# A change to a kernel

A Trainium2 kernel in Tile for eight cores. Each change is traced through the code before it is run; then its result is given, and at the end why.

## The inputs

From the reference program:

~~~python
kernel_name = 'mk_adaln_ffn_d2_seqx_r4_0bfec2'
~~~

The reference program's inputs, by name, type and shape, before any split over the cores:

~~~text
x: bfloat16 [64, 64, 1024]
cond_128: bfloat16 [64, 128]
fside_S_0: bfloat16 [64]
L0_cond_weight: bfloat16 [64, 16, 9]
L0_cond_c_weight: bfloat16 [64, 128]
L0_ffn_base_w: bfloat16 [1024, 1024]
L0_ffn_base_b: bfloat16 [1024]
L0_ffn_A: bfloat16 [64, 1024]
L0_ffn_B: bfloat16 [16, 1024, 64]
L0_ffn_router_w: bfloat16 [16, 1024]
L1_cond_W0: bfloat16 [128, 128]
L1_cond_b0: bfloat16 [128]
L1_cond_W1: bfloat16 [128, 128]
L1_cond_b1: bfloat16 [128]
L1_cond_W2: bfloat16 [128, 8]
L1_cond_b2: bfloat16 [8]
L1_cond_weight: bfloat16 [8, 64, 64, 1]
L1_cond_bias_k: bfloat16 [8, 64]
L1_ffn_base_W: bfloat16 [1024, 1024]
L1_ffn_gate_W: bfloat16 [28, 1024]
L1_ffn_lora_A: bfloat16 [28, 8, 1024]
L1_ffn_lora_B: bfloat16 [28, 1024, 8]
~~~

## The kernel

This version passes the check below.

~~~python
from concourse import bass, mybir
from concourse.libnrt import PhysicalAddress, get_dma_mask_from_physical, logical_to_physical_core_id
BF = mybir.dt.bfloat16
F32 = mybir.dt.float32
ALU = mybir.AluOpType
ACT = mybir.ActivationFunctionType
AX = mybir.AxisListType
CORES = ("core_a", "core_b", "hbm")
def input_shard_spec():
    return {
        "x": (CORES, None, None),
        "cond_128": (CORES, None),
        "L0_ffn_base_w": (CORES, None),
        "L0_ffn_A": (CORES, None),
        "L0_ffn_router_w": (CORES, None),
        "L0_ffn_B": (CORES, None, None),
        "L1_ffn_base_W": (CORES, None),
        "L1_ffn_gate_W": (None, CORES),
        "L1_ffn_lora_A": (None, None, CORES),
        "L1_ffn_lora_B": (None, CORES, None),
    }
def kernel(tc, ins, outs):
    nc = tc.nc
    out = outs[0]
    NT = 4
    with (
        nc.allow_low_precision("bf16 activations"),
        nc.allow_non_contiguous_dma("small strided loads"),
        tc.tile_pool(name="const", bufs=1) as cp,
        tc.tile_pool(name="work", bufs=2) as wp,
        tc.tile_pool(name="dr", bufs=2, space=bass.MemoryType.DRAM) as dp,
        tc.tile_pool(name="acc", bufs=4, space=bass.MemoryType.PSUM) as accp,
        tc.tile_pool(name="tp", bufs=2, space=bass.MemoryType.PSUM) as tpp,
        tc.tile_pool(name="sm", bufs=2, space=bass.MemoryType.PSUM) as smp,
    ):
        def acc():
            return accp.tile([128, 512], F32, tag="acc", name="acc")
        def tpb():
            return tpp.tile([128, 1024], BF, tag="tp", name="tpb")
        def sm():
            return smp.tile([128, 512], F32, tag="sm", name="smp")
        def accb():
            return accp.tile([128, 1024], BF, tag="acc", name="accb")
        def ct(shape, dt, name):
            return cp.tile(shape, dt, name=name, tag=name)
        xp = [ct([128, 1032], BF, f"xp{t}") for t in range(NT)]
        cw = ct([64, 144], BF, "cw")
        cwp = ct([64, 23, 16], BF, "cwp")
        nw = cp.tile([128, 1024], BF, name="nw", tag="n2k", bufs=4)
        nar = cp.tile([10, 1024], BF, name="nar", tag="n2k", bufs=4)
        nB = cp.tile([128, 2, 512], BF, name="nB", tag="n2k", bufs=4)
        nW = cp.tile([128, 1024], BF, name="nW", tag="n2k", bufs=4)
        nla = ct([112, 2, 128], BF, "nla")
        ng_ = ct([28, 128], BF, "ng")
        nlb = ct([28, 1024], BF, "nlb")
        nlT = ct([128, 8, 28], BF, "nlT")
        cnat = ct([8, 128], BF, "cnat")
        ccw = ct([64, 128], BF, "ccw")
        fsb = ct([128, 64], BF, "fsb")
        w0 = ct([128, 128], BF, "w0")
        w1 = ct([128, 128], BF, "w1")
        w2 = ct([128, 8], BF, "w2")
        b0 = ct([128, 1], BF, "b0")
        b1 = ct([128, 1], BF, "b1")
        b2 = ct([8, 8], BF, "b2")
        bk = ct([8, 64], BF, "bk")
        wd = ct([128, 4, 64], BF, "wd")
        wd2 = ct([128, 4, 2, 64], BF, "wd2")
        bbb = ct([128, 1024], BF, "bbb")
        T = ct([128, 2, 8, 64], BF, "T")
        ident = ct([128, 128], BF, "ident")
        i64 = ct([128, 64], BF, "i64")
        m16 = ct([128, 16], BF, "m16")
        mg8 = ct([128, 8], BF, "mg8")
        sel = ct([8, 4, 2, 64], BF, "sel")
        Sx = [ct([128, 8, 130], BF, f"Sx{t}") for t in range(NT)]
        BD = ct([128, 4, 128], BF, "BD")
        wz = ct([128, 128], BF, "wz")
        dum = ct([1, 8], BF, "dum")
        W1 = ct([128, 8, 1104], BF, "W1")
        W2 = ct([128, 8, 1024], BF, "W2")
        W3 = ct([128, 8, 1532], BF, "W3")
        S1 = ct([128, 1104], BF, "S1")
        S2 = ct([128, 1024], BF, "S2")
        S3 = ct([128, 1532], BF, "S3")
        OG = [ct([128, 7, 1024], BF, f"OG{t}") for t in range(NT)]
        ots = [ct([128, 1024], BF, f"ot{t}") for t in range(NT)]
        st = {}
        E = mybir.EngineType
        with tc.collective(
            replica_groups=[list(range(8))],
            shared_outs=[W1[:], W2[:], W3[:], *[o[:] for o in OG]],
            sems=17,
        ) as cc, tc.manual_schedule(engines={E.PE, E.DVE, E.Activation, E.Pool, E.SP}):
            xf = ins["x"].rearrange("n c l -> (n c) l")
            la = ins["L1_ffn_lora_A"].rearrange("e r d -> (e r) d")
            def ldx(eng, t):
                eng.dma_start(out=xp[t][:, 4:1028], in_=xf[t * 128:(t + 1) * 128, :])
            nc.sync.dma_start(out=nw[:], in_=ins["L0_ffn_base_w"][:, :])
            nc.sync.dma_start(out=nar[0:8, :], in_=ins["L0_ffn_A"][:, :])
            ldx(nc.sync, 0)
            nc.sync.dma_start(out=nar[8:10, :], in_=ins["L0_ffn_router_w"][:, :])
            nc.sync.dma_start(out=cw[:], in_=ins["L0_cond_weight"].rearrange("o c k -> o (c k)"))
            ldx(nc.sync, 1)
            nc.sync.dma_start(out=w0[:], in_=ins["L1_cond_W0"][:, :])
            nc.sync.dma_start(out=b0[:], in_=ins["L1_cond_b0"][:].unsqueeze(1))
            ldx(nc.sync, 2)
            nc.sync.dma_start(
                out=nB[:], in_=ins["L0_ffn_B"].rearrange("e (p i) r -> p e (i r)", i=8))
            nc.sync.dma_start(out=w1[:], in_=ins["L1_cond_W1"][:, :])
            nc.sync.dma_start(out=b1[:], in_=ins["L1_cond_b1"][:].unsqueeze(1))
            ldx(nc.sync, 3)
            nc.gpsimd.memset(ident[:], 0.0)
            nc.gpsimd.affine_select(
                out=ident[:], in_=ident[:], compare_op=ALU.not_equal, fill=1.0, base=0,
                pattern=[[-1, 128]], channel_multiplier=1)
            nc.gpsimd.dma_start(out=cnat[:], in_=ins["cond_128"][:, :])
            nc.gpsimd.dma_start(out=ccw[:], in_=ins["L0_cond_c_weight"][:, :])
            nc.gpsimd.dma_start(out=fsb[:], in_=ins["fside_S_0"][:].partition_broadcast(128))
            nc.gpsimd.dma_start(out=w2[:], in_=ins["L1_cond_W2"][:, :])
            nc.gpsimd.dma_start(out=b2[:], in_=ins["L1_cond_b2"][:].partition_broadcast(8))
            nc.gpsimd.dma_start(out=bk[:], in_=ins["L1_cond_bias_k"][:, :])
            nc.vector.memset(wz[:], 0.0)
            nc.vector.memset(dum[:], 0.0)
            nc.vector.memset(cwp[:], 0.0)
            for t in range(NT):
                nc.vector.memset(xp[t][:, 0:4], 0.0)
                nc.vector.memset(xp[t][:, 1028:1032], 0.0)
            nc.vector.memset(BD[:], 0.0)
            nc.vector.tensor_tensor(out=i64[:], in0=ident[:, 0:64], in1=ident[:, 64:128], op=ALU.add)
            nc.vector.reduce_sum(out=m16[:], in_=ident[:].rearrange("p (g c) -> p c g", c=16), axis=AX.X)
            nc.vector.reduce_sum(out=mg8[:], in_=ident[:].rearrange("p (g c) -> p g c", c=16), axis=AX.X)
            nc.scalar.activation(out=dum[:], in_=dum[:], func=ACT.Gelu)
            nc.gpsimd.memset(sel[:], 1.0)
            nc.gpsimd.affine_select(
                out=sel[:], in_=sel[:], compare_op=ALU.is_equal, fill=0.0, base=0,
                pattern=[[-2, 4], [-1, 2], [0, 64]], channel_multiplier=1)
            nc.gpsimd.memset(S3[96:128, 1276:1532], 0.0)
            pz = sm()
            for i in range(26):
                nc.tensor.matmul(pz[:, 0:128], lhsT=wz[:], rhs=wz[:], start=True, stop=True)
            nwv = nw[:].rearrange("o (j p) -> o p j", p=8)
            narv = nar[:].rearrange("o (j p) -> o p j", p=8)
            S1v = S1[:].rearrange("j (p f) -> j p f", p=8)
            p1 = [accb(), accb()]
            for p in range(8):
                nc.tensor.transpose(p1[p // 4][:, p % 4 * 128:(p % 4 + 1) * 128], nwv[:, 7 - p, :], ident[:])
            p1b = tpb()
            for p in range(8):
                nc.tensor.transpose(p1b[:, p * 10:(p + 1) * 10], narv[:, 7 - p, :], ident[0:10, 0:10])
            nc.scalar.copy(out=S1v[:, 0:4, 0:128], in_=p1[0][:, 0:512].rearrange("j (p f) -> j p f", p=4))
            nc.vector.tensor_copy(out=S1v[:, 4:8, 0:128], in_=p1[1][:, 0:512].rearrange("j (p f) -> j p f", p=4))
            nc.vector.tensor_copy(out=S1v[:, :, 128:138], in_=p1b[:, 0:80].rearrange("j (p f) -> j p f", p=8))
            nc.vector.tensor_copy(out=cwp[:, 7:16, :], in_=cw[:].rearrange("o (c k) -> o k c", k=9))
            for h in range(2):
                lo, hi = h * 552, (h + 1) * 552
                inc = cc.remote_dma_broadcast_einops(
                    W1[:, :, lo:hi], S1[:, lo:hi], remote_sem=cc.sems[h], repeat="R p f -> S p R f")
                cc.wait_inc(cc.sems[h], inc, acquire=[W1[:, :, lo:hi]])
            nB2 = cp.tile([128, 8, 128], BF, name="nB2", tag="n2k", bufs=4)
            nc.gpsimd.tensor_copy(out=nB2[:].rearrange("p i (e r) -> p i e r", e=2),
                                  in_=nB[:].rearrange("p e (i r) -> p i e r", i=8))
            def toeplitz():
                pT = tpb()
                for u in range(16):
                    nc.tensor.transpose(
                        pT[:, u * 64:(u + 1) * 64], cwp[:, u:u + 8, :].rearrange("o u c -> o (u c)"), ident[0:64, 0:64])
                nc.vector.tensor_copy(out=T[:].rearrange("p b u o -> p (b u o)"), in_=pT[:])
            def late_loads():
                nc.gpsimd.dma_start(
                    out=wd[:], in_=ins["L1_cond_weight"].rearrange("(h k) o i u -> (k o) h (i u)", k=2))
                nc.gpsimd.dma_start(out=nW[:], in_=ins["L1_ffn_base_W"][:, :])
                nc.gpsimd.dma_start(out=nla[:], in_=la.rearrange("(q p) d -> p q d", q=2))
                nc.gpsimd.dma_start(out=ng_[:], in_=ins["L1_ffn_gate_W"][:, :])
                nc.gpsimd.dma_start(out=nlb[:], in_=ins["L1_ffn_lora_B"].rearrange("e o r -> e (o r)"))
                nc.gpsimd.dma_start(out=bbb[:], in_=ins["L0_ffn_base_b"][:].partition_broadcast(128))
            def shard2():
                p2 = accb()
                for i in range(8):
                    nc.tensor.transpose(p2[:, i * 128:(i + 1) * 128], nB2[:, i, :], ident[:])
                S2v = S2[:].rearrange("k (o i) -> k i o", i=8)
                p2v = p2[:].rearrange("k (i o) -> k i o", i=8)
                nc.scalar.mul(out=S2v, in_=p2v, mul=0.5)
                inc = cc.remote_dma_broadcast_einops(W2[:], S2[:], remote_sem=cc.sems[2], repeat="R p f -> S p R f")
                cc.wait_inc(cc.sems[2], inc, acquire=[W2[:]])
            def send_w3(k, lo, hi):
                inc = cc.remote_dma_broadcast_einops(
                    W3[:, :, lo:hi], S3[:, lo:hi], remote_sem=cc.sems[k], repeat="R p f -> S p R f")
                cc.wait_inc(cc.sems[k], inc, acquire=[W3[:, :, lo:hi]])
            def shard3a():
                p3 = tpb()
                for c in range(8):
                    nc.tensor.transpose(p3[:, c * 128:(c + 1) * 128], nW[:, c * 128:(c + 1) * 128], ident[:])
                nc.scalar.copy(out=S3[:, 0:1024], in_=p3[:])
                send_w3(3, 0, 1024)
            def shard3b():
                p3b = tpb()
                nlv = nlb[:].rearrange("e (o r) -> e r o", r=8)
                for r in range(8):
                    nc.tensor.transpose(p3b[:, 512 + r * 28:512 + (r + 1) * 28], nlv[:, r, :], ident[0:28, 0:28])
                for q in range(2):
                    nc.tensor.transpose(p3b[:, q * 112:(q + 1) * 112], nla[:, q, :], ident[0:112, 0:112])
                nc.tensor.transpose(p3b[:, 224:252], ng_[:], ident[0:28, 0:28])
                nc.vector.tensor_copy(out=nlT[:], in_=p3b[:, 512:736].rearrange("o (r e) -> o r e", r=8))
                nc.vector.tensor_copy(out=S3[:, 1024:1276], in_=p3b[:, 0:252])
            def shard3c():
                p3c = tpb()
                for q in range(2):
                    nc.tensor.transpose(
                        p3c[0:112, q * 128:(q + 1) * 128],
                        nlT[:, 4 * q:4 * q + 4, :].rearrange("o r e -> o (r e)"), ident[:])
                nc.vector.tensor_scalar_mul(out=S3[0:112, 1276:1532], in0=p3c[0:112, 0:256], scalar1=2.0)
                send_w3(4, 1024, 1532)
            cT = ct([128, 72], BF, "cT")
            ctxb = ct([128, 8, 64], F32, "ctxb")
            def ctx():
                pc = smp.tile([128, 1024], BF, tag="sm", name="pc")
                nc.tensor.transpose(pc[:, 0:8], cnat[:], ident[0:8, 0:8])
                nc.tensor.transpose(pc[:, 8:72], ccw[:], ident[0:64, 0:64])
                nc.vector.tensor_copy(out=cT[:], in_=pc[:, 0:72])
            def ctx2():
                px = acc()
                for n in range(8):
                    nc.tensor.matmul(px[:, n * 64:(n + 1) * 64], lhsT=cT[:, n:n + 1].broadcast_to([128, 128]), rhs=cT[:, 8:72], start=True, stop=True)
                nc.vector.tensor_tensor(
                    out=ctxb[:], in0=px[:].rearrange("p (n o) -> p n o", n=8),
                    in1=fsb[:].unsqueeze(1).broadcast_to([128, 8, 64]), op=ALU.add)
            def mlp(i):
                w, b = ((w0, b0), (w1, b1))[i]
                h = cT[:, 0:8] if i == 0 else st["h"]
                ph = sm()
                nc.tensor.matmul(ph[:, 0:8], lhsT=w[:], rhs=h, start=True, stop=True)
                hT_ = ct([128, 8], BF, f"hmlp{i}")
                nc.scalar.activation(out=hT_[:], in_=ph[:, 0:8], func=ACT.Gelu, bias=b[:])
                st["h"] = hT_[:]
            def att_l():
                pa = sm()
                nc.tensor.matmul(pa[0:8, 0:8], lhsT=st["h"], rhs=w2[:], start=True, stop=True)
                al = ct([8, 8], F32, "al")
                nc.vector.tensor_tensor(out=al[:], in0=pa[0:8, 0:8], in1=b2[:], op=ALU.add)
                am = ct([8, 1], F32, "am")
                nc.vector.reduce_max(out=am[:], in_=al[:], axis=AX.X)
                nc.vector.tensor_scalar_mul(out=am[:], in0=am[:], scalar1=-1.0)
                ae = ct([8, 8], F32, "ae")
                asum = ct([8, 1], F32, "asum")
                nc.scalar.activation(out=ae[:], in_=al[:], func=ACT.Exp, bias=am[:], accum_out=asum[:])
                st["ae"] = ae, asum
            def att_s():
                ae, asum = st["ae"]
                nc.vector.reciprocal(out=asum[:], in_=asum[:])
                att = ct([8, 8], BF, "att")
                nc.vector.tensor_scalar_mul(out=att[:], in0=ae[:], scalar1=asum[:])
                st["att"] = att
            aggb = ct([128, 8, 64], F32, "aggb")
            attT = ct([8, 8], BF, "attT")
            D = ct([128, 4, 8, 64], BF, "D")
            def att_t():
                pt = tpb()
                nc.tensor.transpose(pt[0:8, 0:8], st["att"][:], ident[0:8, 0:8])
                nc.vector.tensor_copy(out=attT[:], in_=pt[0:8, 0:8])
            def att_b():
                ps = sm()
                for c in range(4):
                    nc.tensor.matmul(ps[:, c * 8:(c + 1) * 8], lhsT=sel[:, c, :, :].rearrange("k h o -> k (h o)"),
                                     rhs=attT[:], start=True, stop=True)
                pb = acc()
                for n in range(8):
                    nc.tensor.matmul(pb[:, n * 64:(n + 1) * 64], lhsT=attT[:, n:n + 1].broadcast_to([8, 128]), rhs=bk[:], start=True, stop=True)
                attb = ct([128, 4, 8], BF, "attb")
                nc.vector.tensor_copy(out=attb[:], in_=ps[:, 0:32].rearrange("p (c n) -> p c n", c=4))
                nc.scalar.copy(out=aggb[:], in_=pb[:].rearrange("p (n o) -> p n o", n=8))
                st["attb"] = attb
            def mix_d(c):
                nc.gpsimd.tensor_tensor(
                    out=D[:, c, :, :], in0=i64[:].unsqueeze(1).broadcast_to([128, 8, 64]),
                    in1=st["attb"][:, c, :].unsqueeze(2).broadcast_to([128, 8, 64]), op=ALU.mult)
            def mix_w():
                pg = acc()
                for c in range(4):
                    nc.tensor.matmul(pg[:], lhsT=wd2[:, c, :, :].rearrange("p d i -> p (d i)"),
                                     rhs=D[:, c, :, :].rearrange("p n o -> p (n o)"), start=(c == 0), stop=(c == 3))
                pgv = pg[:].rearrange("p (t n o) -> p t n o", t=4, n=2)
                nc.vector.tensor_copy(out=BD[0:64, :, 0:64], in_=pgv[0:64, :, 0, :])
                nc.scalar.copy(out=BD[64:128, :, 64:128], in_=pgv[64:128, :, 1, :])
            xb = [xp[t][:, 4:1028] for t in range(NT)]
            def bias_x(t):
                nc.gpsimd.tensor_tensor(out=xb[t], in0=xb[t], in1=bbb[:], op=ALU.add)
            def copy(fast, dst, src):
                if fast:
                    nc.vector.tensor_copy(out=dst, in_=src)
                else:
                    nc.scalar.copy(out=dst, in_=src)
            hT = [ct([128, 8, 128], BF, f"hT{t}") for t in range(NT)]
            def conv_a(t):
                pq = accb()
                for q in range(8):
                    nc.tensor.transpose(pq[:, q * 128:(q + 1) * 128], xp[t][:, q:q + 1024:8], ident[:])
                xT = wp.tile([128, 8, 8, 16], BF, tag="xT", name="xT")
                pv = pq[:].rearrange("j (q n c) -> j q n c", q=8, n=8)
                xv = xT[:].rearrange("j n q c -> j q n c")
                ed = wp.tile([128, 8, 16], BF, tag="ed", name="ed")
                nc.vector.tensor_tensor(
                    out=ed[:], in0=xp[t][:, 1024:1032].unsqueeze(2).broadcast_to([128, 8, 16]),
                    in1=m16[:].unsqueeze(1).broadcast_to([128, 8, 16]), op=ALU.mult)
                copy(t == 0, xv, pv)
                st["xT", t] = xT
                st["ed", t] = ed
            def conv_b(t):
                xT = st["xT", t]
                pq2 = tpb()
                for n in range(8):
                    nc.tensor.transpose(
                        pq2[:, n * 128:(n + 1) * 128], xT[:, n, :, :].rearrange("j q c -> j (q c)"), ident[:])
                pe = sm()
                nc.tensor.matmul(pe[:, 0:8], lhsT=st["ed", t][:].rearrange("p q c -> p (q c)"), rhs=mg8[:],
                                 start=True, stop=True)
                pv2 = pq2[:].rearrange("p (n j) -> p n j", n=8)
                copy(t < 2, Sx[t][:, :, 0:128], pv2)
                nc.vector.tensor_copy(out=Sx[t][:, :, 128:129], in_=pe[:, 0:8].unsqueeze(2))
            def conv_mm(t):
                for n in range(2):
                    po = acc()
                    for g in range(4):
                        for b in range(2):
                            nc.tensor.matmul(
                                po[:, g * 128:(g + 1) * 128].rearrange("j (p o) -> j p o", p=8),
                                lhsT=Sx[t][:, 4 * n + g, b:b + 128],
                                rhs=T[:, b, :, 16 * g:16 * g + 16], start=(b == 0), stop=(b == 1))
                    nc.vector.tensor_tensor(
                        out=hT[t][:, :, n * 64:(n + 1) * 64].rearrange("j p (g o) -> j g p o", g=4),
                        in0=po[:].rearrange("j (g p o) -> j g p o", g=4, p=8),
                        in1=ctxb[:, 2 * t + n, :].rearrange("j (g o) -> j g o", g=4).unsqueeze(2)
                        .broadcast_to([128, 4, 8, 16]),
                        op=ALU.add)
            W1v = W1[:].rearrange("j r (p f) -> j r p f", p=8)
            x1 = [cp.tile([128, 1024], BF, name=f"x1{t}", tag="n2k", bufs=4) for t in range(NT)]
            yT = [ct([128, 8, 128], BF, f"yT{t}") for t in range(3)]
            def topk_gate(lg, n, eps, out):
                m8 = wp.tile([128, 8], F32, tag="m8", name="m8")
                nc.vector.max(out=m8[:], in_=lg)
                nm = wp.tile([128, 1], F32, tag="nm", name="nm")
                nc.vector.tensor_scalar_mul(out=nm[:], in0=m8[:, 0:1], scalar1=-1.0)
                E = wp.tile([128, n], F32, tag=f"E{n}", name="E")
                Z = wp.tile([128, 1], F32, tag="Z", name="Z")
                Ev = E[:].rearrange("p (a b) -> p a b", b=lg.shape[2]) if len(lg.shape) == 3 else E[:]
                nc.scalar.activation(out=Ev, in_=lg, func=ACT.Exp, bias=nm[:], accum_out=Z[:])
                s = wp.tile([128, 1], F32, tag="s", name="s")
                nc.vector.scalar_tensor_tensor(
                    out=out, in0=lg, scalar=m8[:, 1:2], in1=Ev, op0=ALU.is_ge, op1=ALU.mult, accum_out=s[:])
                if eps:
                    nc.vector.scalar_tensor_tensor(
                        out=s[:], in0=Z[:], scalar=eps, in1=s[:], op0=ALU.mult, op1=ALU.add)
                r = wp.tile([128, 1], F32, tag="r", name="r")
                nc.vector.reciprocal(out=r[:], in_=s[:])
                return r
            def logits0(t):
                ps0 = sm()
                pv = ps0[:, 0:80].rearrange("p (r f) -> p r f", r=8)
                for p in range(8):
                    nc.tensor.matmul(pv, lhsT=hT[t][:, p, :], rhs=W1v[:, :, p, 128:138],
                                     start=(p == 0), stop=(p == 7))
                hid = pv[:, :, 0:8]
                if t < 2:
                    Em = wp.tile([128, 16], F32, tag="Em16", name="Em")
                    r = topk_gate(pv[:, :, 8:10], 16, 1e-6, Em[:].rearrange("p (a b) -> p a b", b=2))
                    hs = wp.tile([128, 64], BF, tag="hs", name="hs")
                    nc.vector.tensor_scalar_mul(
                        out=hs[:].rearrange("p (a b) -> p a b", a=8), in0=hid, scalar1=r[:])
                    P = wp.tile([128, 16, 64], BF, tag="P", name="P", bufs=1)
                    nc.vector.tensor_tensor(
                        out=P[:], in0=hs[:].unsqueeze(1).broadcast_to([128, 16, 64]),
                        in1=Em[:].unsqueeze(2).broadcast_to([128, 16, 64]), op=ALU.mult)
                    st["P", t] = P
                else:
                    hE = wp.tile([128, 144], BF, tag="hE", name="hE")
                    r = topk_gate(pv[:, :, 8:10], 16, 1e-6, hE[:, 128:144].rearrange("p (b a) -> p a b", b=2))
                    for d in range(2):
                        nc.vector.tensor_scalar_mul(
                            out=hE[:, 64 * d:64 * d + 64].rearrange("p (a b) -> p a b", a=8), in0=hid, scalar1=r[:])
                    st["hE", t] = hE
            def spread_p(t):
                hE = st["hE", t]
                pp = tpb()
                nc.tensor.transpose(pp[0:16, 128:256], hE[:, 128:144], ident[:])
                nc.tensor.transpose(pp[:, 0:128], hE[:, 0:128], ident[:])
                eT = wp.tile([16, 128], BF, tag="eT", name="eT")
                nc.vector.tensor_copy(out=eT[:], in_=pp[0:16, 128:256])
                h2 = wp.tile([128, 128], BF, tag="h2", name="h2")
                nc.scalar.copy(out=h2[:], in_=pp[:, 0:128])
                eD = dp.tile([16, 128], BF, tag="eD", name="eD")
                nc.sync.dma_start(out=eD[:], in_=eT[:])
                cb = cp.tile([128, 8, 128], BF, tag="S2" if t == 2 else "S1", name="cb")
                ea = eD[:]
                src = bass.AP(ea.tensor, ea.offset, [[1024, 2], [0, 64], [1, 1024]])
                nc.sync.dma_start(out=cb[:].rearrange("p c m -> p (c m)"), in_=src)
                st["cb", t] = cb, h2
            def mul_p(t):
                cb, h2 = st["cb", t]
                PT = wp.tile([128, 8, 128], BF, tag="PT", name="PT")
                nc.vector.tensor_tensor(
                    out=PT[:], in0=cb[:], in1=h2[:].unsqueeze(1).broadcast_to([128, 8, 128]), op=ALU.mult)
                st["PT", t] = PT
            def base0(t, h, ps):
                if (t, h) not in st:
                    st[t, h] = acc()
                av = st[t, h][:].rearrange("p (r f) -> p r f", r=4)
                for p in ps:
                    nc.tensor.matmul(av, lhsT=hT[t][:, p, :], rhs=W1v[:, 4 * h:4 * h + 4, p, 0:128],
                                     start=(p == 0), stop=False)
            def tr_p(t):
                P = st["P", t]
                pp = tpb()
                for c in range(8):
                    nc.tensor.transpose(pp[:, c * 128:(c + 1) * 128],
                                        P[:, 2 * c:2 * c + 2, :].rearrange("p e r -> p (e r)"), ident[:])
                PT = wp.tile([128, 8, 128], BF, tag="PT", name="PT")
                ppv = pp[:].rearrange("p (c m) -> p c m", c=8)
                nc.scalar.copy(out=PT[:], in_=ppv)
                st["PT", t] = PT
            def delta0(t, h):
                PT, a = st["PT", t], st[t, h]
                for c in range(8):
                    nc.tensor.matmul(a[:], lhsT=PT[:, c, :], rhs=W2[:, c, h * 512:(h + 1) * 512],
                                     start=False, stop=(c == 7))
                nc.vector.tensor_tensor(out=x1[t][:, h * 512:(h + 1) * 512], in0=a[:],
                                        in1=xb[t][:, h * 512:(h + 1) * 512], op=ALU.add)
            def cond1(t):
                y = yT[t % 3]
                for h in range(2):
                    py = acc()
                    for c in range(4):
                        d = 4 * h + c
                        nc.tensor.matmul(py[:, c * 128:(c + 1) * 128], lhsT=x1[t][:, d * 128:(d + 1) * 128],
                                         rhs=BD[:, t, :], start=True, stop=True)
                    nc.vector.tensor_tensor(
                        out=y[:, 4 * h:4 * h + 4, :], in0=py[:].rearrange("p (c m) -> p c m", c=4),
                        in1=aggb[:, 2 * t:2 * t + 2, :].rearrange("p n o -> p (n o)").unsqueeze(1)
                        .broadcast_to([128, 4, 128]), op=ALU.add)
            def logits1(t):
                y = yT[t % 3]
                ps1 = sm()
                for c in range(8):
                    nc.tensor.matmul(ps1[:, 0:252], lhsT=y[:, c, :], rhs=W3[:, c, 1024:1276],
                                     start=(c == 0), stop=(c == 7))
                Em = wp.tile([128, 28], F32, tag="Em28", name="Em")
                r = topk_gate(ps1[:, 224:252], 28, 0.0, Em[:])
                H = wp.tile([128, 8, 28], BF, tag="H", name="H")
                nc.vector.scalar_tensor_tensor(
                    out=H[:], in0=ps1[:, 0:224].rearrange("p (e r) -> p r e", e=28), scalar=r[:],
                    in1=Em[:].unsqueeze(1).broadcast_to([128, 8, 28]), op0=ALU.mult, op1=ALU.mult)
                st["H", t] = H
            def base1(t, i, w, cs=range(8)):
                n = w // 128
                if ("o", t, i) not in st:
                    st["o", t, i] = acc()
                a = st["o", t, i]
                y = yT[t % 3]
                av = a[:, 0:w].rearrange("p (r f) -> p r f", r=n)
                for c in cs:
                    nc.tensor.matmul(av, lhsT=y[:, c, :], rhs=W3[:, n * i:n * i + n, c * 128:(c + 1) * 128],
                                     start=(c == 0), stop=False)
            def tr_h(t):
                H = st["H", t]
                pp = tpb()
                for q in range(2):
                    nc.tensor.transpose(pp[0:112, q * 128:(q + 1) * 128],
                                        H[:, 4 * q:4 * q + 4, :].rearrange("p r e -> p (r e)"), ident[:])
                HT = wp.tile([112, 2, 128], BF, tag="HT", name="HT")
                nc.scalar.copy(out=HT[:], in_=pp[0:112, 0:256].rearrange("p (q m) -> p q m", q=2))
                st["HT", t] = HT
            def lora1(t, i, w):
                n = w // 128
                a, HT = st["o", t, i], st["HT", t]
                av = a[:, 0:w].rearrange("p (r f) -> p r f", r=n)
                for q in range(2):
                    nc.tensor.matmul(
                        av, lhsT=HT[:, q, :], rhs=W3[0:112, n * i:n * i + n, 1276 + q * 128:1276 + (q + 1) * 128],
                        start=False, stop=(q == 1))
                nc.vector.tensor_tensor(out=ots[t][:, w * i:w * i + w], in0=a[:, 0:w],
                                        in1=x1[t][:, w * i:w * i + w], op=ALU.add)
            def out1(t, i, w):
                base1(t, i, w)
                lora1(t, i, w)
            conv_a(0)
            ctx()
            toeplitz()
            conv_a(1)
            ctx2()
            conv_b(0)
            conv_a(2)
            conv_b(1)
            mlp(0)
            shard2()
            late_loads()
            conv_mm(0)
            conv_a(3)
            mlp(1)
            conv_mm(1)
            conv_b(2)
            conv_b(3)
            att_l()
            conv_mm(2)
            att_s()
            conv_mm(3)
            base0(0, 0, range(4))
            att_t()
            base0(0, 1, range(4))
            att_b()
            logits0(0)
            base0(0, 0, range(4, 8))
            base0(0, 1, range(4, 8))
            nc.gpsimd.tensor_copy(out=wd2[:], in_=wd[:].unsqueeze(2).broadcast_to([128, 4, 2, 64]))
            bias_x(0)
            mix_d(0)
            mix_d(1)
            logits0(1)
            base0(1, 0, range(8))
            tr_p(0)
            shard3a()
            base0(1, 1, range(8))
            shard3b()
            for t in (1, 2, 3):
                bias_x(t)
                if t < 3:
                    mix_d(t + 1)
            delta0(0, 0)
            shard3c()
            tr_p(1)
            delta0(0, 1)
            logits0(2)
            delta0(1, 0)
            mix_w()
            delta0(1, 1)
            cond1(0)
            spread_p(2)
            base0(2, 0, range(8))
            cond1(1)
            base0(2, 1, range(8))
            mul_p(2)
            logits1(0)
            delta0(2, 0)
            delta0(2, 1)
            tr_h(0)
            logits0(3)
            logits1(1)
            cond1(2)
            out1(0, 0, 512)
            spread_p(3)
            out1(0, 1, 512)
            base0(3, 0, range(8))
            logits1(2)
            base0(3, 1, range(4))
            tr_h(1)
            base0(3, 1, range(4, 8))
            out1(1, 0, 512)
            mul_p(3)
            out1(1, 1, 512)
            tr_h(2)
            out1(2, 0, 256)
            delta0(3, 0)
            delta0(3, 1)
            base1(2, 1, 256)
            cond1(3)
            lora1(2, 1, 256)
            base1(2, 2, 256, range(4))
            logits1(3)
            base1(2, 2, 256, range(4, 8))
            lora1(2, 2, 256)
            out1(2, 3, 256)
            base1(3, 0, 256)
            tr_h(3)
            base1(3, 1, 256, range(4))
            lora1(3, 0, 256)
            base1(3, 1, 256, range(4, 8))
            lora1(3, 1, 256)
            out1(3, 2, 256)
            out1(3, 3, 256)
            pieces = [(t, 512 * h, 512) for t in range(2) for h in range(2)]
            pieces += [(t, 256 * i, 256) for t in (2, 3) for i in range(4)]
            pieces = [(t, lo, w, cc.sems[5 + k]) for k, (t, lo, w) in enumerate(pieces)]
            ov = out.rearrange("(r t n) c l -> r t (n c) l", r=8, t=NT)
            ovr = out.rearrange("(r t n) c l -> t (n c) r l", r=8, t=NT)
            def phys(arm, rank):
                return logical_to_physical_core_id(arm.logical - arm.logical % 8 + rank, arm.node_id_4)
            for arm in tc.SwitchCoreId([mybir.EngineType.Pool, mybir.EngineType.SP], n=256):
                rank = arm.logical % 8
                root = phys(arm, 0)
                if rank:
                    pa = PhysicalAddress.from_phys(root, node_id=arm.node_id_4)
                    for t, lo, w, sem in pieces:
                        cc.remote_dma(
                            OG[t][:, rank - 1, lo:lo + w], ots[t][:, lo:lo + w], remote_sem=sem,
                            pid=pa.pnc, routing_id=pa.rid,
                            dma_engine_mask=get_dma_mask_from_physical(arm.pa.phys, root))
                else:
                    inc = sum(bin(get_dma_mask_from_physical(phys(arm, r), root)).count("1") for r in range(1, 8))
                    for t, lo, w, sem in pieces:
                        nc.sync.dma_start(out=ov[0, t][:, lo:lo + w], in_=ots[t][:, lo:lo + w])
                        cc.wait_inc(sem, inc, acquire=[OG[t][:, :, lo:lo + w]])
                        nc.sync.dma_start(out=ovr[t][:, 1:8, lo:lo + w], in_=OG[t][:, :, lo:lo + w])
~~~

## The check

Each version is built for the chip and then run in the instruction-level simulator with its race detector on. The run must end, and the outputs must be finite and agree with the reference within bounds. A version can fail by a data race, a semaphore race, a deadlock, NaN or inf, wrong values, a read of memory that it has not written, or a refusal by the build. The simulator fills memory that was never written with NaN and refuses most reads of bytes that still belong to an earlier tile. Tile gives a tile its slot at its first write; tiles of one tag take their slots in the order in which the code first writes them, while other ready work may be reordered; a deadlock over slots is found when the kernel is built. The race detector takes semaphore waits and drains, with what follows from them, as order. Queue order serves between TensorE's matmuls and transposes, except in the row-tile case below; on another engine it does not order a compute instruction's write after an earlier compute instruction's read, whatever the distance. It also counts as data races, when nothing orders them, two engines on one PSUM bank and 32-partition quadrant, reads included; two matmuls from different row tiles of one tiling mode into one bank and quadrant; and two Pool instructions in which different Q7 cores both read or both write the same 16 partitions, the cores being counted from each operand's start partition. A wait on an engine's compute instruction covers its earlier compute instructions. Most reads of SBUF or PSUM bytes last written under another tensor's name are refused, padding included.

## Change 1, to the kernel above

~~~diff
--- before.py
+++ after.py
@@ -52,8 +52,7 @@
         nW = cp.tile([128, 1024], BF, name="nW", tag="n2k", bufs=4)
         nla = ct([112, 2, 128], BF, "nla")
         ng_ = ct([28, 128], BF, "ng")
-        nlb = ct([28, 1024], BF, "nlb")
-        nlT = ct([128, 8, 28], BF, "nlT")
+        nlb = ct([128, 28, 8], BF, "nlb")
         cnat = ct([8, 128], BF, "cnat")
         ccw = ct([64, 128], BF, "ccw")
         fsb = ct([128, 64], BF, "fsb")
@@ -84,7 +83,9 @@
         S2 = ct([128, 1024], BF, "S2")
         S3 = ct([128, 1532], BF, "S3")
         OG = [ct([128, 7, 1024], BF, f"OG{t}") for t in range(NT)]
-        ots = [ct([128, 1024], BF, f"ot{t}") for t in range(NT)]
+        xc = {t: cp.tile([128, 1032], BF, name=f"xc{t}", tag=f"ot{t - 2}") for t in (2, 3)}
+        xq = {t: cp.tile([128, 8, 130], BF, name=f"xq{t}", tag=f"ot{t}") for t in (2, 3)}
+        xD = {t: dp.tile([8, 128, 130], BF, name=f"xD{t}", tag="xD") for t in (2, 3)}
         st = {}
         E = mybir.EngineType
         with tc.collective(
@@ -102,14 +103,12 @@
             nc.sync.dma_start(out=nar[8:10, :], in_=ins["L0_ffn_router_w"][:, :])
             nc.sync.dma_start(out=cw[:], in_=ins["L0_cond_weight"].rearrange("o c k -> o (c k)"))
             ldx(nc.sync, 1)
+            nc.sync.dma_start(
+                out=nB[:], in_=ins["L0_ffn_B"].rearrange("e (p i) r -> p e (i r)", i=8))
             nc.sync.dma_start(out=w0[:], in_=ins["L1_cond_W0"][:, :])
             nc.sync.dma_start(out=b0[:], in_=ins["L1_cond_b0"][:].unsqueeze(1))
-            ldx(nc.sync, 2)
-            nc.sync.dma_start(
-                out=nB[:], in_=ins["L0_ffn_B"].rearrange("e (p i) r -> p e (i r)", i=8))
             nc.sync.dma_start(out=w1[:], in_=ins["L1_cond_W1"][:, :])
             nc.sync.dma_start(out=b1[:], in_=ins["L1_cond_b1"][:].unsqueeze(1))
-            ldx(nc.sync, 3)
             nc.gpsimd.memset(ident[:], 0.0)
             nc.gpsimd.affine_select(
                 out=ident[:], in_=ident[:], compare_op=ALU.not_equal, fill=1.0, base=0,
@@ -117,25 +116,19 @@
             nc.gpsimd.dma_start(out=cnat[:], in_=ins["cond_128"][:, :])
             nc.gpsimd.dma_start(out=ccw[:], in_=ins["L0_cond_c_weight"][:, :])
             nc.gpsimd.dma_start(out=fsb[:], in_=ins["fside_S_0"][:].partition_broadcast(128))
-            nc.gpsimd.dma_start(out=w2[:], in_=ins["L1_cond_W2"][:, :])
-            nc.gpsimd.dma_start(out=b2[:], in_=ins["L1_cond_b2"][:].partition_broadcast(8))
-            nc.gpsimd.dma_start(out=bk[:], in_=ins["L1_cond_bias_k"][:, :])
             nc.vector.memset(wz[:], 0.0)
             nc.vector.memset(dum[:], 0.0)
             nc.vector.memset(cwp[:], 0.0)
-            for t in range(NT):
-                nc.vector.memset(xp[t][:, 0:4], 0.0)
-                nc.vector.memset(xp[t][:, 1028:1032], 0.0)
+            for z in (xp[0], xp[1], xc[2], xc[3]):
+                nc.vector.memset(z[:, 0:4], 0.0)
+                nc.vector.memset(z[:, 1028:1032], 0.0)
+            for t in (2, 3):
+                nc.vector.memset(xq[t][:, :, 129:130], 0.0)
             nc.vector.memset(BD[:], 0.0)
             nc.vector.tensor_tensor(out=i64[:], in0=ident[:, 0:64], in1=ident[:, 64:128], op=ALU.add)
             nc.vector.reduce_sum(out=m16[:], in_=ident[:].rearrange("p (g c) -> p c g", c=16), axis=AX.X)
             nc.vector.reduce_sum(out=mg8[:], in_=ident[:].rearrange("p (g c) -> p g c", c=16), axis=AX.X)
             nc.scalar.activation(out=dum[:], in_=dum[:], func=ACT.Gelu)
-            nc.gpsimd.memset(sel[:], 1.0)
-            nc.gpsimd.affine_select(
-                out=sel[:], in_=sel[:], compare_op=ALU.is_equal, fill=0.0, base=0,
-                pattern=[[-2, 4], [-1, 2], [0, 64]], channel_multiplier=1)
-            nc.gpsimd.memset(S3[96:128, 1276:1532], 0.0)
             pz = sm()
             for i in range(26):
                 nc.tensor.matmul(pz[:, 0:128], lhsT=wz[:], rhs=wz[:], start=True, stop=True)
@@ -157,6 +150,17 @@
                 inc = cc.remote_dma_broadcast_einops(
                     W1[:, :, lo:hi], S1[:, lo:hi], remote_sem=cc.sems[h], repeat="R p f -> S p R f")
                 cc.wait_inc(cc.sems[h], inc, acquire=[W1[:, :, lo:hi]])
+            xg = ins["x"].rearrange("n (g c) l -> c (n g) l", g=4)
+            for t in (2, 3):
+                nc.gpsimd.dma_start(out=xc[t][:, 4:1028], in_=xg[:, 8 * t:8 * t + 8, :])
+            nc.gpsimd.dma_start(out=w2[:], in_=ins["L1_cond_W2"][:, :])
+            nc.gpsimd.dma_start(out=b2[:], in_=ins["L1_cond_b2"][:].partition_broadcast(8))
+            nc.gpsimd.dma_start(out=bk[:], in_=ins["L1_cond_bias_k"][:, :])
+            nc.gpsimd.memset(sel[:], 1.0)
+            nc.gpsimd.affine_select(
+                out=sel[:], in_=sel[:], compare_op=ALU.is_equal, fill=0.0, base=0,
+                pattern=[[-2, 4], [-1, 2], [0, 64]], channel_multiplier=1)
+            nc.gpsimd.memset(S3[96:128, 1276:1532], 0.0)
             nB2 = cp.tile([128, 8, 128], BF, name="nB2", tag="n2k", bufs=4)
             nc.gpsimd.tensor_copy(out=nB2[:].rearrange("p i (e r) -> p i e r", e=2),
                                   in_=nB[:].rearrange("p e (i r) -> p i e r", i=8))
@@ -167,13 +171,24 @@
                         pT[:, u * 64:(u + 1) * 64], cwp[:, u:u + 8, :].rearrange("o u c -> o (u c)"), ident[0:64, 0:64])
                 nc.vector.tensor_copy(out=T[:].rearrange("p b u o -> p (b u o)"), in_=pT[:])
             def late_loads():
+                nc.gpsimd.dma_start(out=bbb[:], in_=ins["L0_ffn_base_b"][:].partition_broadcast(128))
                 nc.gpsimd.dma_start(
                     out=wd[:], in_=ins["L1_cond_weight"].rearrange("(h k) o i u -> (k o) h (i u)", k=2))
                 nc.gpsimd.dma_start(out=nW[:], in_=ins["L1_ffn_base_W"][:, :])
+                for t in (2, 3):
+                    nc.gpsimd.tensor_copy(
+                        out=xq[t][:, :, 0:129], in_=xc[t][:].rearrange("p (j q) -> p q j", q=8))
+                    nc.sync.dma_start(out=xD[t][:].rearrange("q p j -> p q j"), in_=xq[t][:])
                 nc.gpsimd.dma_start(out=nla[:], in_=la.rearrange("(q p) d -> p q d", q=2))
                 nc.gpsimd.dma_start(out=ng_[:], in_=ins["L1_ffn_gate_W"][:, :])
-                nc.gpsimd.dma_start(out=nlb[:], in_=ins["L1_ffn_lora_B"].rearrange("e o r -> e (o r)"))
-                nc.gpsimd.dma_start(out=bbb[:], in_=ins["L0_ffn_base_b"][:].partition_broadcast(128))
+                nc.gpsimd.dma_start(out=nlb[:], in_=ins["L1_ffn_lora_B"].rearrange("e o r -> o e r"))
+                for t in (2, 3):
+                    xd = xD[t][:]
+                    nc.sync.dma_start(
+                        out=Sx[t][:].rearrange("p e j -> p (e j)"),
+                        in_=bass.AP(xd.tensor, xd.offset, [[1040, 128], [1, 1040]]))
+                ldx(nc.sync, 2)
+                ldx(nc.sync, 3)
             def shard2():
                 p2 = accb()
                 for i in range(8):
@@ -195,21 +210,15 @@
                 send_w3(3, 0, 1024)
             def shard3b():
                 p3b = tpb()
-                nlv = nlb[:].rearrange("e (o r) -> e r o", r=8)
-                for r in range(8):
-                    nc.tensor.transpose(p3b[:, 512 + r * 28:512 + (r + 1) * 28], nlv[:, r, :], ident[0:28, 0:28])
+                nlv = nlb[:].rearrange("o e r -> o (e r)")
                 for q in range(2):
                     nc.tensor.transpose(p3b[:, q * 112:(q + 1) * 112], nla[:, q, :], ident[0:112, 0:112])
                 nc.tensor.transpose(p3b[:, 224:252], ng_[:], ident[0:28, 0:28])
-                nc.vector.tensor_copy(out=nlT[:], in_=p3b[:, 512:736].rearrange("o (r e) -> o r e", r=8))
-                nc.vector.tensor_copy(out=S3[:, 1024:1276], in_=p3b[:, 0:252])
-            def shard3c():
-                p3c = tpb()
                 for q in range(2):
                     nc.tensor.transpose(
-                        p3c[0:112, q * 128:(q + 1) * 128],
-                        nlT[:, 4 * q:4 * q + 4, :].rearrange("o r e -> o (r e)"), ident[:])
-                nc.vector.tensor_scalar_mul(out=S3[0:112, 1276:1532], in0=p3c[0:112, 0:256], scalar1=2.0)
+                        p3b[0:112, 256 + q * 128:256 + (q + 1) * 128], nlv[:, q * 112:(q + 1) * 112], ident[:])
+                nc.vector.tensor_copy(out=S3[:, 1024:1276], in_=p3b[:, 0:252])
+                nc.vector.tensor_scalar_mul(out=S3[0:112, 1276:1532], in0=p3b[0:112, 256:512], scalar1=2.0)
                 send_w3(4, 1024, 1532)
             cT = ct([128, 72], BF, "cT")
             ctxb = ct([128, 8, 64], F32, "ctxb")
@@ -335,6 +344,7 @@
             W1v = W1[:].rearrange("j r (p f) -> j r p f", p=8)
             x1 = [cp.tile([128, 1024], BF, name=f"x1{t}", tag="n2k", bufs=4) for t in range(NT)]
             yT = [ct([128, 8, 128], BF, f"yT{t}") for t in range(3)]
+            ots = [cp.tile([128, 1024], BF, name=f"ot{t}", tag=f"ot{t}") for t in range(NT)]
             def topk_gate(lg, n, eps, out):
                 m8 = wp.tile([128, 8], F32, tag="m8", name="m8")
                 nc.vector.max(out=m8[:], in_=lg)
@@ -444,10 +454,10 @@
                                      start=(c == 0), stop=(c == 7))
                 Em = wp.tile([128, 28], F32, tag="Em28", name="Em")
                 r = topk_gate(ps1[:, 224:252], 28, 0.0, Em[:])
-                H = wp.tile([128, 8, 28], BF, tag="H", name="H")
+                H = wp.tile([128, 28, 8], BF, tag="H", name="H")
                 nc.vector.scalar_tensor_tensor(
-                    out=H[:], in0=ps1[:, 0:224].rearrange("p (e r) -> p r e", e=28), scalar=r[:],
-                    in1=Em[:].unsqueeze(1).broadcast_to([128, 8, 28]), op0=ALU.mult, op1=ALU.mult)
+                    out=H[:], in0=ps1[:, 0:224].rearrange("p (e r) -> p e r", e=28), scalar=r[:],
+                    in1=Em[:].unsqueeze(2).broadcast_to([128, 28, 8]), op0=ALU.mult, op1=ALU.mult)
                 st["H", t] = H
             def base1(t, i, w, cs=range(8)):
                 n = w // 128
@@ -464,7 +474,7 @@
                 pp = tpb()
                 for q in range(2):
                     nc.tensor.transpose(pp[0:112, q * 128:(q + 1) * 128],
-                                        H[:, 4 * q:4 * q + 4, :].rearrange("p r e -> p (r e)"), ident[:])
+                                        H[:, 14 * q:14 * q + 14, :].rearrange("p e r -> p (e r)"), ident[:])
                 HT = wp.tile([112, 2, 128], BF, tag="HT", name="HT")
                 nc.scalar.copy(out=HT[:], in_=pp[0:112, 0:256].rearrange("p (q m) -> p q m", q=2))
                 st["HT", t] = HT
@@ -487,52 +497,48 @@
             conv_a(1)
             ctx2()
             conv_b(0)
-            conv_a(2)
-            conv_b(1)
             mlp(0)
             shard2()
             late_loads()
+            conv_b(1)
             conv_mm(0)
-            conv_a(3)
             mlp(1)
             conv_mm(1)
-            conv_b(2)
-            conv_b(3)
             att_l()
-            conv_mm(2)
+            base0(0, 0, range(4))
             att_s()
-            conv_mm(3)
-            base0(0, 0, range(4))
+            base0(0, 1, range(4))
             att_t()
-            base0(0, 1, range(4))
+            base0(1, 0, range(4))
             att_b()
             logits0(0)
             base0(0, 0, range(4, 8))
             base0(0, 1, range(4, 8))
+            logits0(1)
             nc.gpsimd.tensor_copy(out=wd2[:], in_=wd[:].unsqueeze(2).broadcast_to([128, 4, 2, 64]))
             bias_x(0)
             mix_d(0)
             mix_d(1)
-            logits0(1)
-            base0(1, 0, range(8))
+            base0(1, 0, range(4, 8))
             tr_p(0)
-            shard3a()
             base0(1, 1, range(8))
-            shard3b()
             for t in (1, 2, 3):
                 bias_x(t)
                 if t < 3:
                     mix_d(t + 1)
             delta0(0, 0)
-            shard3c()
+            shard3a()
             tr_p(1)
             delta0(0, 1)
+            shard3b()
+            conv_mm(2)
+            delta0(1, 0)
             logits0(2)
-            delta0(1, 0)
+            delta0(1, 1)
+            conv_mm(3)
             mix_w()
-            delta0(1, 1)
+            spread_p(2)
             cond1(0)
-            spread_p(2)
             base0(2, 0, range(8))
             cond1(1)
             base0(2, 1, range(8))
~~~

### Trace

1. The hunks, in order.
   - `nlb` becomes `[128, 28, 8]` and `nlT` goes.
   - `xc[2..3]` take tags `ot0`/`ot1`, `xq[2..3]` take `ot2`/`ot3`, and DRAM tiles `xD` take tag `xD` (bufs 2).
   - SP loads: `nB` comes earlier; `ldx` 2 and 3 move to `late_loads`.
   - Pool loads and memsets of `w2`, `b2`, `bk`, `sel`, `S3` move after the W1 sends. Pads are now set on `xp[0]`, `xp[1]`, `xc`, and column 129 of `xq`.
   - `late_loads` gains a Pool copy, an SP store to `xD`, an SP load of `Sx`, and a new `nlb` load.
   - `shard3b` absorbs `shard3c`.
   - `ots` are created later, under tags `ot{t}`.
   - `H` becomes `[128, 28, 8]`, and `tr_h` slices it by `14q`.
   - The calls are reordered; `conv_a(2)`, `conv_a(3)`, `conv_b(2)`, `conv_b(3)` go.

2. Does the x load match in shape and strides? `"n (g c) l -> c (n g) l"` has n stride 65536 and g stride 16384, four g, so (n g) merges. The slice is [16, 8, 1024] against `xc[t][:, 4:1028]`, [128, 1024]. Counts agree: 131072 each. The `cb` load likewise pairs [2, 64, 1024] with [128, 1024] through `dma_start`. Partition p of `xc` holds c = p // 8 and group e = p % 8. There is no cast, because the old SP loads already moved x into BF tiles.

3. Does the trip through DRAM rebuild `Sx`? Since 1032 = 129·8, `xq[p, q, j] = xc[p, 8j+q]` for j 0..128. The store puts it at flat q·16640 + p·130 + j. The reload gives partition P the 1040 elements from 1040·P, which are rows 8P..8P+7.
   - P=0: q=0, c=0, e=0..7.
   - P=17: rows 136..143 are q=1, p=8..15, so c=1.
   - P=127: rows 1016..1023 are q=7, p=120..127, so c=15.
   
   Thus P = 16q + c. The old path gave partition `(q c)`, free index n (a group of 16 rows), and value `xp[16n+c, q+8j]`. Row 16n+c of tile t is sample 2t + n//4, channel 16(n%4)+c, which is exactly e=n. Column j=128 is padded position 1024+q, formerly supplied by `ed`. The layouts agree.

4. Who writes every byte read? The pads `z[:, 0:4]` and `z[:, 1028:1032]` cover `xc`, and the DMA covers 4..1027. `xq` columns 0..128 come from Pool and 129 from VectorE. The store therefore writes all 130 columns of `xD`, and the reload writes all of `Sx`. `xp[2]` and `xp[3]` keep unwritten pads, but their only remaining reader is `xb[t] = xp[t][:, 4:1028]`. No `nlT` or `shard3c` reference is left.

5. Is the DRAM read ordered behind the store? Both go out on SP. The Trainium skill's page "DMA: Bandwidth & Descriptors" says queue placement does not order them and a semaphore wait is required. The reload builds its `bass.AP` from `xd.tensor` and `xd.offset` of a pool tile, so the access is attributed to `xD[t]` and the framework supplies the wait. Its span, 128·1040 = 133120, equals the tile's 8·128·130. This ordering is therefore tracked, with nothing out of bounds.

6. Can the shared tags bite? `ot0` holds `xc[2]`, last read by the Pool copy; `ots[0]` is first written in `lora1(0, 0, 512)`, far later. `ot2` holds `xq[2]`, last read by the SP store, before `ots[2]`. `ot1` and `ot3` behave alike. These four slots grow by at most 32 bytes each, while `nlb` falls from 2048 to 448 bytes and `nlT` disappears, so space shrinks.
   
   For `n2k`, first writes remain nw, nar, nB, nB2, nW, x1[0..3]. `nW` can take nw's slot. `x1[0]` is now written before `shard3a` reads `nW`, but the slots of nar, nB and nB2 are free by then. `x1[3]` comes after `shard3a`. No cycle appears.

7. The acc tag has four slots. `base0(0,0)`, `base0(0,1)` and `base0(1,0)` now hold three; `pb` in `att_b` takes the fourth. ACT copies `pb` out to `aggb`, and `base0(1,1)` gets that slot. Does anything PE needs sit behind this? The `aggb` copy depends only on `pb`, already traced. `delta0(0,0)` and `delta0(0,1)` then free two slots before `conv_mm(2)` asks for two in turn. `delta0(1,0)` and `delta0(1,1)` precede `conv_mm(3)`, `mix_w` and `cond1(0)`. Strict rotation would give the fifth tile a held slot, but the previous order of two bases, pb, two bases would have too, and a free slot exists here. The split group (1,0) has `start` only at p=0 and owns its bank.

8. `P` has bufs=1. `logits0(1)` on VectorE must wait for `tr_p(0)` on PE. Between them PE has only `base0(1, 0, range(4, 8))`, with its slot already held, and `tr_p(0)` needs `P(0)`, written earlier, and a tp slot freed by the `attT` copy or earlier ones. VectorE has nothing blocked that PE requires. The wait resolves.

9. Pool and SP together: SP's `xD` store waits for the Pool copy; `Sx` and `ldx` follow; Pool's `bias_x(2)` and `bias_x(3)` wait for `ldx`. Each dependency points back in trace order, Pool copy before SP loads before Pool bias. The W3 sends are traced after that on every core, with semaphores and ranges unchanged, so their counts stand. `sel` and the `S3[96:128]` memset still precede their users. The Pool operands of the new copy both start at partition 0 and lie in SBUF, so they are legal.

10. The LoRA layout: `nlb` is [o, e, r], and columns 112q..112q+111 are e=14q..14q+13, r=0..7. Transposed, they occupy `p3b[0:112, 256+128q:…]`, ending at 512 of the 1024 slots, clear of 0..251. Both reads are VectorE reads after the transposes, and 252..255 are not read. `H` rows are (e r) with the same 14q blocks, and `ps1` is already (e r); `Em` broadcasts over r. Product rows pair equally on both sides, and the factor 2.0 remains. Each transpose has even length and begins at an even slot, so the paired-word writes land in place. The nlb load has 3584 runs of 16 bytes, about 224 per engine, within the allowed non-contiguous loads.

11. `spread_p(2)` before `cond1(0)` needs `hE` from `logits0(2)`, traced earlier, and `cb` reuses `S2`, whose broadcast was issued in `shard2`; the tile release covers it. `conv_mm(2)` precedes `logits0(2)`, and `conv_mm(3)` precedes `logits0(3)`.

12. Forecast: no place leads to a failure. The riskiest new access is the hand-built read of `xD`, closed by `bass.AP(xd.tensor, xd.offset, [[1040, 128], [1, 1040]])`, which stays inside a fully written tile and names its tensor. A residual doubt is the shape mismatch in the Pool load of `xc`. A pass is expected.

Verdict before the run: it passes the check (chance of passing: 85 in 100).

### Result

The version passed the check.

## Why change 1 passed

A near version read memory that it had not written, or went out of bounds:

~~~text
concourse.bass_interp.WorkerFailure: Worker process crashed during simulation: 1 (exit code 1), 2 (exit code 1), 3 (exit code 1), 4 (exit code 1), 5 (exit code 1), 7 (exit code 1), 8 (exit code 1)
Worker 1 raised RuntimeError: Attempt to read data for sbuf tensor xq2_162 (id: 57) accessed memory that's partially uninitialized
(The other workers' errors are in this exception's `raised`, and on stderr.)
~~~

From that version to this one:

~~~diff
--- before.py
+++ after.py
@@ -123,4 +123,6 @@
                 nc.vector.memset(z[:, 0:4], 0.0)
                 nc.vector.memset(z[:, 1028:1032], 0.0)
+            for t in (2, 3):
+                nc.vector.memset(xq[t][:, :, 129:130], 0.0)
             nc.vector.memset(BD[:], 0.0)
             nc.vector.tensor_tensor(out=i64[:], in0=ident[:, 0:64], in1=ident[:, 64:128], op=ALU.add)
~~~

The easiest place to break is the SP store `nc.sync.dma_start(out=xD[t][:].rearrange("q p j -> p q j"), in_=xq[t][:])`. It reads all 130 columns of each q row, but the Pool copy fills only `xq[t][:, :, 0:129]`, because 1032 = 129·8. The added `nc.vector.memset(xq[t][:, :, 129:130], 0.0)` writes the last column, so every byte is written under xq's own name.

The near version lacks exactly that memset. Its message names `xq2` as "partially uninitialized". The instruction is not named, but the store is the only reader of `xq`. The rule comes from the message and the stated check. No result depends on column 129: `lhsT=Sx[t][:, 4 * n + g, b:b + 128]` with b = 0 or 1 ends at column 128.

The rest holds by layout. Flat position q·16640 + p·130 + j, reloaded in strides of 1040, puts q·16 + c on the partition and e·130 + j in the row, which is what `conv_mm` expects. The reload's `bass.AP` names xD's tensor, and the run with the race detector on reported no race between store and reload.

On a chip. No chip run of this version is shown, and a pass in the simulator leaves that open.

The trace in hindsight. Step 4 decided it: it gave columns 0..128 to Pool and 129 to VectorE before the full-width store, which is the very gap in the near version. Step 3's mapping and step 5's 128·1040 = 133120 = 8·128·130 recount correctly, as do the 3584 runs and 224 per engine in step 10. Step 5 took it as given that the framework tracks a hand-built DRAM pattern; the run settles this for the simulator. Step 12's doubt about the [16, 8, 1024] source against a [128, 1024] destination is settled too. Steps 6 and 7 rested on an assumption about slot choice, and the build found no deadlock there.

To carry over. When a tile is padded past the data that fills it and then moved whole by a DMA, check that the padding is written under that tile's name before the DMA, even if no later instruction uses those values.
